# Recommender tower: embedding gathers, two pairwise interaction layers, three-layer top network

A Trainium2 kernel in raw Bass, and a series of changes to it. Each change is traced through the code, then its result is given.

The kernel handles 512 samples as 32 chunks, each one block of 128 samples by four embedding columns, with loops unrolled by two. Pool gathers embedding rows block by block. ScalarE and TensorE turn a chunk, SP shifts it through a DRAM scratch, and VectorE multiplies field pairs that TensorE contracts with `w0` into `cur_bank`. The result is split into high and low parts and multiplied by `w1`; ScalarE and VectorE scale the products by `x0`, Pool sums them in a tree, and VectorE folds them into `sum2`. Counting semaphores such as `paired`, `multiplied`, `for_act`, `mac`, `tree` and `folded` order the five engine programs, and preparation of the next chunks is placed at fixed slots of the current one.

## The inputs

The reference program's inputs, by name, type and shape:

~~~text
dense_ctx: float32 [512, 16]
ids: int32 [512, 32]
tbl_0: float32 [125000, 32]
tbl_1: float32 [1250, 32]
tbl_2: float32 [12500, 32]
tbl_3: float32 [12500, 32]
tbl_4: float32 [12500, 32]
tbl_5: float32 [12500, 32]
tbl_6: float32 [1250, 32]
tbl_7: float32 [1250, 32]
tbl_8: float32 [125000, 32]
tbl_9: float32 [1000, 32]
tbl_10: float32 [1250, 32]
tbl_11: float32 [1250, 32]
tbl_12: float32 [1000, 32]
tbl_13: float32 [125000, 32]
tbl_14: float32 [125000, 32]
tbl_15: float32 [125000, 32]
tbl_16: float32 [1250, 32]
tbl_17: float32 [1250, 32]
tbl_18: float32 [125000, 32]
tbl_19: float32 [125000, 32]
tbl_20: float32 [1250, 32]
tbl_21: float32 [12500, 32]
tbl_22: float32 [1000, 32]
tbl_23: float32 [12500, 32]
tbl_24: float32 [12500, 32]
tbl_25: float32 [1250, 32]
tbl_26: float32 [1000, 32]
tbl_27: float32 [1000, 32]
tbl_28: float32 [1000, 32]
tbl_29: float32 [1250, 32]
tbl_30: float32 [1000, 32]
tbl_31: float32 [1000, 32]
W_top1: float32 [272, 512]
b_top1: float32 [512]
W_top2: float32 [512, 256]
b_top2: float32 [256]
W_top3: float32 [256, 1]
L0_rec_filter_0: float32 [1, 1024, 128]
L0_rec_filter_1: float32 [1, 4096, 128]
~~~

## The kernel

This version passes the check below.

~~~python
from contextlib import ExitStack
import concourse.bass as bass
from concourse import mybir
FP32 = mybir.dt.float32
FP32R = mybir.dt.float32r
INT32 = mybir.dt.int32
ALU = mybir.AluOpType
ACT = mybir.ActivationFunctionType
B, F, D = 512, 32, 32
N1 = N2 = 128
DENSE, H1, H2 = 16, 512, 256
P = 128
BLOCKS = B // P
DC = 4
COLS = DC * P
CPB = D // DC
CHUNKS = BLOCKS * CPB
HG = COLS // N2
GROUPS = F // HG
EACH = GROUPS // 2
SLOTS = DC * GROUPS
SHIFTS = F // 2
COPIES = P // F
UNROLL = 2
CPAIRS = DC // 2
TREE = 3
TOTALS = 4
DVE_PAIR = {3: 0, 7: 1, 11: 2, 15: 3, 19: 4}
DVE_LOW16, DVE_LOW = 15, 27
PE_PRODUCT = {12: 1, 17: 0, 19: 2, 22: 3, 24: 4}
PRODUCT_ORDER = [1, 0, 2, 3, 4]
ACT_X0, ACT_HIGH16, ACT_HIGH = 1, 9, 25
ACT_TURN, PE_TURN, ACT_TURNED = 4, 8, 12
STEPS = 5
def dlrm_tower(nc, ids, tables, w0_ab, w0_ba, w0_half, w1, w_top1, b_top1, w_top2, b_top2, w_top3, dense_t,
               identity, parity, x0_dram, out):
    ctx = ExitStack()
    with ctx:
        def sb(name, shape, dt=FP32):
            return ctx.enter_context(nc.sbuf_tensor(name, shape, dt))
        def sem(name):
            return ctx.enter_context(nc.semaphore(name))
        ident = sb("ident", [P, P])
        ids_sb = sb("ids_sb", [P, BLOCKS, F], INT32)
        ids_next = sb("ids_next", [P, F], INT32)
        rows_next = sb("rows_next", [P, F, D])
        rows = sb("rows", [P, BLOCKS, F, D])
        x0 = [sb(f"x0_{i}", [P, F, DC]) for i in range(2)]
        turn_in = sb("turn_in", [P, DC * F])
        turned = sb("turned", [P, P])
        x4 = [sb(f"x4_{i}", [P, COLS]) for i in range(2)]
        shifts = [sb(f"shifts_{i}", [P, STEPS, COLS]) for i in range(2)]
        pair = [sb(f"pair_{i}", [P, COLS]) for i in range(3)]
        pair16 = sb("pair16", [P, COLS])
        pair16_hl = sb("pair16_hl", [P, COLS], FP32R)
        w0_sb = sb("w0_sb", [P, STEPS - 1, N1])
        w0_t = sb("w0_t", [P, STEPS - 1, N1])
        w0_half_sb = sb("w0_half_sb", [P, N1])
        w0_half_r = sb("w0_half_r", [P, N1], FP32R)
        w0_half_hl = sb("w0_half_hl", [P, N1], FP32R)
        parity_sb = sb("parity_sb", [P, 2])
        w1_sb = sb("w1_sb", [P, F, N2])
        w1_high = sb("w1_high", [P, F * N2], FP32R)
        w1_low = sb("w1_low", [P, F * N2], FP32R)
        cur_high = [sb(f"cur_high_{i}", [P, COLS], FP32R) for i in range(2)]
        cur_low = [sb(f"cur_low_{i}", [P, COLS], FP32R) for i in range(2)]
        sum1 = sb("sum1", [P, BLOCKS, DC, P])
        acc = sb("acc", [P, 4, 2, N2])
        parts = [[sb(f"parts_{i}{j}", [P, EACH * HG * N2]) for j in range(2)] for i in range(2)]
        half = sb("half", [P, 1024 + 512])
        left = [sb(f"left_{i}", [P, 2, 2, N2]) for i in range(TOTALS)]
        total = sb("total", [P, 2, N2])
        sum2 = sb("sum2", [P, BLOCKS, 2, N2])
        z2_rows = sb("z2_rows", [P, BLOCKS, N2])
        wt1 = sb("wt1", [P, 2, H1])
        wt1_dense = sb("wt1_dense", [DENSE, H1])
        wt2 = sb("wt2", [P, H1 // P, H2])
        wt3 = sb("wt3", [P, H2 // P])
        bt1 = sb("bt1", [P, H1 // P])
        bt2 = sb("bt2", [P, H2 // P])
        dense_sb = sb("dense_sb", [DENSE, B])
        z1 = sb("z1", [P, B])
        z1_half = sb("z1_half", [P, BLOCKS, 2, P])
        z2 = sb("z2", [P, B])
        free = w1_sb[:].rearrange("p h n -> p (h n)")
        a1 = free[:, 0:H1 // P * B].rearrange("p (k b) -> p k b", b=B)
        a2 = free[:, H1 // P * B:(H1 + H2) // P * B].rearrange("p (k b) -> p k b", b=B)
        y_sb = sb("y_sb", [1, B])
        bank = [ctx.enter_context(nc.psum_tensor(f"bank{i}", [P, COLS], FP32)) for i in range(8)]
        dve_bank, act_bank, cur_bank, turn_bank = bank[0:4], bank[4:6], bank[6], bank[7]
        ids_in = sem("ids_in")
        w1_in = sem("w1_in")
        w0_in = sem("w0_in")
        top_in = sem("top_in")
        zeroed = sem("zeroed")
        w1_high_done = sem("w1_high_done")
        w1_low_done = sem("w1_low_done")
        w0_done = sem("w0_done")
        w0_half_high = sem("w0_half_high")
        gathered = sem("gathered")
        ids_moved = sem("ids_moved")
        rows_ready = sem("rows_ready")
        x0_ready = sem("x0_ready")
        turn_ready = sem("turn_ready")
        transposed = sem("transposed")
        turned_ready = sem("turned_ready")
        written = sem("written")
        loaded = sem("loaded")
        paired = sem("paired")
        high16 = sem("high16")
        low16 = sem("low16")
        multiplied = sem("multiplied")
        cur_high_ready = sem("cur_high_ready")
        cur_low_ready = sem("cur_low_ready")
        for_dve = sem("for_dve")
        for_act = sem("for_act")
        mac = sem("mac")
        act_prod = sem("act_prod")
        tree = sem("tree")
        left_free = sem("left_free")
        folded = sem("folded")
        z1_step = sem("z1_step")
        z2_turned = sem("z2_turned")
        z2_ready = sem("z2_ready")
        top_product = sem("top_product")
        top_relu = sem("top_relu")
        y_ready = sem("y_ready")
        y_out = sem("y_out")
        block = ctx.enter_context(nc.Block())
        MACS = HG * EACH
        WRITES, LOADS = 2, 1 + STEPS
        def wait(eng, semaphore, value):
            if not isinstance(value, int) or value > 0:
                eng.wait_ge(semaphore, value)
        def block_of(chunk):
            if isinstance(chunk, int):
                return chunk // CPB
            return (chunk >> (CPB.bit_length() - 1)).with_bounds(min_val=0, max_val=BLOCKS - 1)
        def in_block(chunk):
            if isinstance(chunk, int):
                return chunk % CPB
            return (chunk & (CPB - 1)).with_bounds(min_val=0, max_val=CPB - 1)
        def body_loop(eng, body):
            body(0, True, False)
            with eng.Fori(1, CHUNKS // UNROLL - 1) as turn:
                body(turn * UNROLL, False, False)
            body(CHUNKS - UNROLL, False, True)
        @block.sync
        def _(sp):
            sp.dma_start(ids_sb[:], ids.rearrange("(k p) f -> p k f", p=P)).then_inc(ids_in, 16)
            sp.dma_start(ident[:], identity).then_inc(w0_in, 16)
            sp.dma_start(w0_sb[:], w0_ab).then_inc(w0_in, 16)
            sp.dma_start(w0_t[:], w0_ba).then_inc(w0_in, 16)
            sp.dma_start(w0_half_sb[:], w0_half).then_inc(w0_in, 16)
            sp.dma_start(parity_sb[:], parity).then_inc(w0_in, 16)
            sp.dma_start(w1_sb[:], w1.rearrange("(h m) n -> m h n", h=F)).then_inc(w1_in, 16)
            sp.dma_start(wt1[:], w_top1[0:2 * P, :].rearrange("(k p) n -> p k n", p=P)).then_inc(top_in, 16)
            sp.dma_start(wt1_dense[:], w_top1[2 * P:, :]).then_inc(top_in, 16)
            sp.dma_start(wt2[:], w_top2.rearrange("(k p) n -> p k n", p=P)).then_inc(top_in, 16)
            sp.dma_start(wt3[:], w_top3).then_inc(top_in, 16)
            sp.dma_start(bt1[:], b_top1).then_inc(top_in, 16)
            sp.dma_start(bt2[:], b_top2).then_inc(top_in, 16)
            sp.dma_start(dense_sb[:], dense_t).then_inc(top_in, 16)
            def shift_through_dram(c, u):
                sp.wait_ge(turned_ready, c + 1)
                wait(sp, loaded, (c - 1) * (LOADS * 16))
                to = x0_dram[u]
                for first_field, fields in ((0, F), (F, SHIFTS)):
                    if first_field > 0:
                        wait(sp, paired, (c - 1) * STEPS)
                    sp.dma_start(to[first_field:first_field + fields, :].rearrange("f (d b) -> (f d) b", d=DC),
                                 turned[0:fields * DC, :]).then_inc(written, 16)
                sp.wait_ge(written, (c + 1) * (WRITES * 16))
                def load(dst, first_field, field_step):
                    src = bass.AP(to.tensor, to.offset + first_field * COLS,
                                  [[COLS, F], [field_step * COLS, COPIES], [1, COLS]])
                    sp.dma_start(dst, src).then_inc(loaded, 16)
                load(x4[u][:], 0, 0)
                load(shifts[u][:, 0, :], SHIFTS, 0)
                for step in range(1, STEPS):
                    load(shifts[u][:, step, :], (step - 1) * COPIES, 1)
            shift_through_dram(0, 0)
            shift_through_dram(1, 1)
            def body(first_chunk, first, last):
                for u in range(UNROLL):
                    if not last:
                        shift_through_dram(first_chunk + u + 2, u)
            body_loop(sp, body)
            sp.wait_ge(y_ready, 1)
            sp.dma_start(out.rearrange("b o -> o b"), y_sb[:]).then_inc(y_out, 16)
            sp.wait_ge(y_out, 16)
        @block.gpsimd
        def _(pool):
            pool.wait_ge(ids_in, 16)
            for f in range(F):
                nc.gpsimd.indirect_dma_start(
                    out=rows[:, 0, f, :], out_offset=None, in_=tables[f],
                    in_offset=bass.IndirectOffsetOnAxis(ids_sb[:, 0, f:f + 1], 0)).then_inc(gathered, 16)
            def sum_parts(pair_no, t):
                tile = pair_no * 2 + t % 2
                src, width, at = parts[t // 2 % 2][t % 2], EACH * HG * N2 // 2, 0
                if t % 2 == 0:
                    pool.wait_ge(act_prod, (pair_no + 1) * (2 * EACH))
                    pool.wait_ge(mac, (pair_no + 1) * (2 * MACS))
                for level in range(TREE):
                    if level > 0:
                        pool.wait_ge(tree, tile * TREE + level)
                    if level == TREE - 1:
                        dst = left[t // 2 % TOTALS][:, t % 2, :, :].rearrange("p l n -> p (l n)")
                        pool.wait_ge(left_free, pair_no + 1)
                    else:
                        dst = half[:, at:at + width]
                    nc.gpsimd.tensor_tensor(dst, src[:, 0:width], src[:, width:2 * width],
                                            ALU.add).then_inc(tree, 1)
                    src, at, width = dst, at + width, width // 2
            tiles = CPB * DC
            rows_at = tiles - 2 * DC - 3
            EARLY = F * (tiles - 1 - rows_at) // tiles
            late = {t: [] for t in range(tiles)}
            for f in range(EARLY, F):
                late[(f - EARLY) * (rows_at - 1) // (F - EARLY)].append(f)
            for f in range(EARLY):
                late[rows_at + 1 + f * (tiles - 1 - rows_at) // EARLY].append(f)
            def gather(f):
                nc.gpsimd.indirect_dma_start(
                    out=rows_next[:, f, :], out_offset=None, in_=tables[f],
                    in_offset=bass.IndirectOffsetOnAxis(ids_next[:, f:f + 1], 0)).then_inc(gathered, 16)
            def fetch_ids(k):
                nc.gpsimd.tensor_copy(ids_next[:], ids_sb[:, bass.ds(k, 1), :].rearrange(
                    "p o f -> p (o f)")).then_inc(ids_moved, 1)
                pool.wait_ge(ids_moved, k)
            def block_body(k, next_block, one_after):
                for t in range(tiles):
                    sum_parts(k * (tiles // 2) + t // 2, t)
                    if next_block and t == rows_at:
                        pool.wait_ge(gathered, (k + 2) * (F * 16))
                        nc.gpsimd.tensor_copy(
                            rows[:, bass.ds(k + 1, 1), :, :].rearrange("p o f d -> p (o f d)"),
                            rows_next[:].rearrange("p f d -> p (f d)")).then_inc(rows_ready, 1)
                        if one_after:
                            fetch_ids(k + 2)
                            pool.wait_ge(rows_ready, k + 2)
                    if (next_block and t < rows_at) or (one_after and t > rows_at):
                        for f in late[t]:
                            gather(f)
            pool.wait_ge(gathered, F * 16)
            nc.gpsimd.memset(half[:, 0:1], 0.0).then_inc(rows_ready, 1)
            fetch_ids(1)
            for f in range(EARLY):
                gather(f)
            with pool.Fori(0, BLOCKS - 2) as k:
                block_body(k, True, True)
            block_body(BLOCKS - 2, True, False)
            block_body(BLOCKS - 1, False, False)
        def rows_of(c):
            return rows[:, bass.ds(block_of(c), 1), :, bass.ds(in_block(c) * DC, DC)].rearrange("p o f d -> p (o f) d")
        def act_x0_waits(act, c):
            wait(act, act_prod, (c - 1) * (2 * EACH * CPAIRS))
            wait(act, mac, (c - 1) * (2 * MACS * CPAIRS))
        def act_x0(act, c, u):
            nc.scalar.copy(x0[u][:], rows_of(c)).then_inc(x0_ready, 1)
        def act_turn_waits(act, c):
            act.wait_ge(rows_ready, block_of(c) + 1)
            wait(act, transposed, c)
        def act_turn(act, c):
            nc.scalar.copy(turn_in[:].rearrange("p (f d) -> p f d", d=DC), rows_of(c)).then_inc(turn_ready, 1)
        def act_turned(act, c):
            act.wait_ge(transposed, c + 1)
            wait(act, written, c * (WRITES * 16))
            nc.scalar.copy(turned[:], turn_bank[:, 0:P]).then_inc(turned_ready, 1)
        def act_high16(act, c):
            act.wait_ge(paired, c * STEPS + 1)
            wait(act, multiplied, (c - 1) * STEPS + 2)
            nc.scalar.copy(pair16_hl[:], pair16[:]).then_inc(high16, 1)
        def act_high(act, c, u):
            act.wait_ge(multiplied, (c + 1) * STEPS)
            wait(act, for_dve, (c - 1) * (2 * EACH * CPAIRS))
            nc.scalar.activation(cur_high[u][:], cur_bank[:], ACT.Relu).then_inc(cur_high_ready, 1)
        @block.scalar
        def _(act):
            act.wait_ge(w0_in, 5 * 16)
            nc.scalar.copy(w0_half_r[:], w0_half_sb[:]).then_inc(w0_half_high, 1)
            act.wait_ge(w1_in, 16)
            nc.scalar.copy(w1_high[:], w1_sb[:].rearrange("m h n -> m (h n)")).then_inc(w1_high_done, 1)
            act_turn_waits(act, 0)
            act_turn(act, 0)
            act_turned(act, 0)
            act_turn_waits(act, 1)
            act_turn(act, 1)
            act_turned(act, 1)
            act_x0(act, 0, 0)
            act_high16(act, 0)
            act_high(act, 0, 0)
            def body(first_chunk, first, last):
                for u in range(UNROLL):
                    c = first_chunk + u
                    for q in range(CPAIRS):
                        pair_no = c * CPAIRS + q
                        if q == 0:
                            act.wait_ge(x0_ready, c + 1)
                        wait(act, tree, (pair_no - 2) * (2 * TREE) + TREE + 1)
                        for e in range(EACH):
                            for ab in range(2):
                                slot = q * 2 * GROUPS + 4 * e + ab
                                if slot == ACT_X0 and not (last and u == UNROLL - 1):
                                    act_x0_waits(act, c + 1)
                                if slot == ACT_TURN and not last:
                                    act_turn_waits(act, c + 2)
                                act.wait_ge(for_act, (pair_no * EACH + e) * 2 + ab + 1)
                                for i in range(HG):
                                    h, at = 2 * e * HG + i, (e * HG + i) * N2
                                    ins = nc.scalar.activation(
                                        parts[q][ab][:, at:at + N2], act_bank[ab][:, i * N2:(i + 1) * N2],
                                        ACT.Copy, scale=x0[u][:, h, 2 * q + ab:2 * q + ab + 1])
                                ins.then_inc(act_prod, 1)
                                if slot == ACT_X0 and not (last and u == UNROLL - 1):
                                    act_x0(act, c + 1, 1 - u)
                                if slot == ACT_HIGH16 and not (last and u == UNROLL - 1):
                                    act_high16(act, c + 1)
                                if slot == ACT_HIGH and not (last and u == UNROLL - 1):
                                    act_high(act, c + 1, 1 - u)
                                if slot == ACT_TURN and not last:
                                    act_turn(act, c + 2)
                                if slot == ACT_TURNED and not last:
                                    act_turned(act, c + 2)
            body_loop(act, body)
            act.wait_ge(z2_turned, 1)
            nc.scalar.copy(z2[:], bank[0][:]).then_inc(z2_ready, 1)
            act.wait_ge(top_in, 7 * 16)
            for i in range(H1 // P):
                act.wait_ge(top_product, i + 1)
                nc.scalar.activation(a1[:, i, :], bank[1 + i][:], ACT.Relu,
                                     bias=bt1[:, i:i + 1]).then_inc(top_relu, 1)
            for i in range(H2 // P):
                act.wait_ge(top_product, H1 // P + i + 1)
                nc.scalar.activation(a2[:, i, :], bank[5 + i][:], ACT.Relu,
                                     bias=bt2[:, i:i + 1]).then_inc(top_relu, 1)
            act.wait_ge(top_product, H1 // P + H2 // P + 1)
            nc.scalar.copy(y_sb[:], bank[7][0:1, :]).then_inc(y_ready, 1)
        def dve_pair(dve, c, u, step):
            dve.wait_ge(loaded, (c + 1) * (LOADS * 16))
            if step == 0:
                wait(dve, low16, c)
                wait(dve, high16, c)
                dst = pair16
            else:
                before = {1: (c - 1) * STEPS + 5, 2: (c - 1) * STEPS + 3, 3: (c - 1) * STEPS + 4,
                          4: c * STEPS + 1}[step]
                wait(dve, multiplied, before)
                dst = pair[step % 3]
            nc.vector.tensor_tensor(dst[:], shifts[u][:, step, :], x4[u][:], ALU.mult).then_inc(paired, 1)
        def dve_low16(dve, c):
            dve.wait_ge(high16, c + 1)
            nc.vector.tensor_tensor(pair16_hl[P // 2:, :], pair16[P // 2:, :], pair16_hl[P // 2:, :].bitcast(FP32),
                                    ALU.subtract).then_inc(low16, 1)
        def dve_low(dve, c, u, k):
            dve.wait_ge(cur_high_ready, c + 1)
            wait(dve, for_dve, (c - 1) * (2 * EACH * CPAIRS))
            nc.vector.scalar_tensor_tensor(
                out=cur_low[u][:], in0=cur_bank[:], scalar=0.0, in1=cur_high[u][:].bitcast(FP32),
                op0=ALU.max, op1=ALU.subtract).then_inc(cur_low_ready, 1)
            s1 = sum1[:, bass.ds(k, 1), :, :].rearrange("p o d b -> p (o d b)")
            wait(dve, cur_low_ready, c * 2)
            nc.vector.scalar_tensor_tensor(
                out=s1, in0=cur_bank[:], scalar=0.0, in1=s1, op0=ALU.max, op1=ALU.add).then_inc(cur_low_ready, 1)
        def dve_fold(dve, pair_no, q4, k):
            dve.wait_ge(tree, (pair_no + 1) * (2 * TREE))
            wait(dve, folded, pair_no)
            nc.vector.tensor_tensor(total[:], left[q4][:, :, 0, :], left[q4][:, :, 1, :],
                                    ALU.add).then_inc(left_free, 1)
            dve.wait_ge(left_free, pair_no + TOTALS + 1)
            s2 = sum2[:, bass.ds(k, 1), :, :].rearrange("p o t n -> p (o t n)")
            nc.vector.scalar_tensor_tensor(
                out=s2, in0=total[:].rearrange("p t n -> p (t n)"), scalar=0.0, in1=s2, op0=ALU.max,
                op1=ALU.add).then_inc(folded, 1)
        @block.vector
        def _(dve):
            nc.vector.memset(sum1[:], 0.0).then_inc(zeroed, 1)
            nc.vector.memset(sum2[:], 0.0).then_inc(zeroed, 1)
            nc.vector.memset(total[:], 0.0).then_inc(left_free, TOTALS)
            dve.wait_ge(w0_in, 5 * 16)
            nc.vector.tensor_tensor(w0_sb[:], w0_sb[:], w0_t[:], ALU.add).then_inc(w0_done, 1)
            dve.wait_ge(w0_half_high, 1)
            dve.wait_ge(w0_done, 1)
            nc.vector.tensor_scalar(w0_t[:, 0, :], w0_half_sb[:], parity_sb[:, 0:1], None, ALU.mult).then_inc(w0_done, 1)
            dve.wait_ge(w0_done, 2)
            nc.vector.scalar_tensor_tensor(
                out=w0_half_hl[:], in0=w0_half_r[:].bitcast(FP32), scalar=parity_sb[:, 1:2], in1=w0_t[:, 0, :],
                op0=ALU.mult, op1=ALU.add).then_inc(w0_done, 1)
            dve.wait_ge(w1_high_done, 1)
            nc.vector.tensor_tensor(w1_low[:], w1_sb[:].rearrange("m h n -> m (h n)"), w1_high[:].bitcast(FP32),
                                    ALU.subtract).then_inc(w1_low_done, 1)
            dve.wait_ge(zeroed, 2)
            for step in range(STEPS):
                dve_pair(dve, 0, 0, step)
                if step == 1:
                    dve_low16(dve, 0)
            dve_low(dve, 0, 0, 0)
            def body(first_chunk, first, last):
                for u in range(UNROLL):
                    c = first_chunk + u
                    for q in range(CPAIRS):
                        pair_no = c * CPAIRS + q
                        for e in range(EACH):
                            dve.wait_ge(for_dve, (pair_no * EACH + e + 1) * 2)
                            for n in range(e * HG, (e + 1) * HG):
                                for ab in range(2):
                                    i, h = n % HG, (2 * e + 1) * HG + n % HG
                                    before = dst = acc[:, u * CPAIRS + q, ab, :]
                                    if n == 0:
                                        before = parts[q][ab][:, 0:N2]
                                        dve.wait_ge(act_prod, pair_no * (2 * EACH) + ab + 1)
                                    else:
                                        dve.wait_ge(mac, pair_no * (2 * MACS) + 2 * n + ab - 1)
                                    if n == MACS - 1:
                                        dst = parts[q][ab][:, 0:N2]
                                    nc.vector.scalar_tensor_tensor(
                                        out=dst, in0=dve_bank[e % 2 * 2 + ab][:, i * N2:(i + 1) * N2],
                                        scalar=x0[u][:, h, 2 * q + ab:2 * q + ab + 1], in1=before, op0=ALU.mult,
                                        op1=ALU.add).then_inc(mac, 1)
                            slot = q * 2 * GROUPS + 4 * e + 3
                            if e == EACH - 2 and not (first and u == 0):
                                dve_fold(dve, pair_no - CPAIRS, (u - 1) * CPAIRS % 4 + q, block_of(c - 1))
                            if last and u == UNROLL - 1:
                                continue
                            if slot == DVE_LOW16:
                                dve_low16(dve, c + 1)
                            if slot in DVE_PAIR:
                                dve_pair(dve, c + 1, 1 - u, DVE_PAIR[slot])
                            if slot == DVE_LOW:
                                dve_low(dve, c + 1, 1 - u, block_of(c + 1))
            body_loop(dve, body)
            for q in range(CPAIRS):
                dve_fold(dve, (CHUNKS - 1) * CPAIRS + q, CPAIRS + q, BLOCKS - 1)
            dve.wait_ge(folded, CHUNKS * CPAIRS)
            nc.vector.tensor_tensor(z2_rows[:], sum2[:, :, 0, :], sum2[:, :, 1, :], ALU.add).then_inc(z1_step, 1)
            dve.wait_ge(cur_low_ready, CHUNKS * 2)
            nc.vector.tensor_tensor(z1_half[:], sum1[:, :, 0:2, :], sum1[:, :, 2:4, :], ALU.add).then_inc(z1_step, 1)
            dve.wait_ge(z1_step, 2)
            nc.vector.tensor_tensor(z1[:].rearrange("p (k b) -> p k b", k=BLOCKS), z1_half[:, :, 0, :],
                                    z1_half[:, :, 1, :], ALU.add).then_inc(z1_step, 1)
        def pe_turn(pe, c):
            pe.wait_ge(turn_ready, c + 1)
            wait(pe, turned_ready, c)
            nc.tensor.transpose(turn_bank[:, 0:P], turn_in[:], ident[:]).then_inc(transposed, 1)
        def pe_product(pe, c, step):
            if step == PRODUCT_ORDER[0]:
                wait(pe, cur_low_ready, c * 2)
            if step == 0:
                pe.wait_ge(low16, c + 1)
                ins = nc.tensor.matmul(cur_bank[:], w0_half_hl[:], pair16_hl[:], start=False, stop=False)
            else:
                pe.wait_ge(paired, c * STEPS + step + 1)
                ins = nc.tensor.matmul(cur_bank[:], w0_sb[:, step - 1, :], pair[step % 3][:],
                                       start=step == PRODUCT_ORDER[0], stop=step == PRODUCT_ORDER[-1])
            ins.then_inc(multiplied, 1)
        @block.tensor
        def _(pe):
            pe.wait_ge(w0_in, 5 * 16)
            pe_turn(pe, 0)
            pe_turn(pe, 1)
            pe.wait_ge(w0_done, 3)
            for step in PRODUCT_ORDER:
                pe_product(pe, 0, step)
            pe.wait_ge(w1_low_done, 1)
            def body(first_chunk, first, last):
                for u in range(UNROLL):
                    c = first_chunk + u
                    for q in range(CPAIRS):
                        pair_no = c * CPAIRS + q
                        for g in range(GROUPS):
                            e = g // 2
                            for ab in range(2):
                                if g % 2 == 0:
                                    dst, ready = act_bank[ab], for_act
                                    wait(pe, act_prod, (pair_no * EACH + e - 1) * 2 + ab + 1)
                                else:
                                    dst, ready = dve_bank[e % 2 * 2 + ab], for_dve
                                    wait(pe, mac, (pair_no * EACH + e - 1) * (2 * HG))
                                t = 2 * q + ab
                                cols, fields = slice(t * P, (t + 1) * P), slice(g * COLS, (g + 1) * COLS)
                                slot = q * 2 * GROUPS + 2 * g + ab
                                if slot == 0:
                                    pe.wait_ge(cur_high_ready, c + 1)
                                nc.tensor.matmul(dst[:], cur_high[u][:, cols], w1_high[:, fields],
                                                 start=True, stop=False)
                                nc.tensor.matmul(dst[:], cur_high[u][:, cols], w1_low[:, fields],
                                                 start=False, stop=False)
                                if slot == 0:
                                    pe.wait_ge(cur_low_ready, c * 2 + 1)
                                nc.tensor.matmul(dst[:], cur_low[u][:, cols], w1_high[:, fields],
                                                 start=False, stop=True).then_inc(ready, 1)
                                if slot in PE_PRODUCT and not (last and u == UNROLL - 1):
                                    pe_product(pe, c + 1, PE_PRODUCT[slot])
                                if slot == PE_TURN and not last:
                                    pe_turn(pe, c + 2)
            body_loop(pe, body)
            pe.wait_ge(z1_step, 1)
            for k in range(BLOCKS):
                last = nc.tensor.transpose(bank[0][:, k * P:(k + 1) * P], z2_rows[:, k, :], ident[:])
            last.then_inc(z2_turned, 1)
            pe.wait_ge(top_in, 7 * 16)
            pe.wait_ge(z1_step, 3)
            pe.wait_ge(act_prod, CHUNKS * DC * EACH)
            for i in range(H1 // P):
                n = slice(i * P, (i + 1) * P)
                nc.tensor.matmul(bank[1 + i][:], wt1[:, 0, n], z1[:], start=True, stop=False)
                nc.tensor.matmul(bank[1 + i][:], wt1_dense[:, n], dense_sb[:], start=False, stop=False)
                if i == 0:
                    pe.wait_ge(z2_ready, 1)
                nc.tensor.matmul(bank[1 + i][:], wt1[:, 1, n], z2[:], start=False, stop=True).then_inc(top_product, 1)
            for i in range(H2 // P):
                for k in range(H1 // P):
                    if i == 0:
                        pe.wait_ge(top_relu, k + 1)
                    ins = nc.tensor.matmul(bank[5 + i][:], wt2[:, k, i * P:(i + 1) * P], a1[:, k, :],
                                           start=k == 0, stop=k == H1 // P - 1)
                ins.then_inc(top_product, 1)
            for k in range(H2 // P):
                pe.wait_ge(top_relu, H1 // P + k + 1)
                ins = nc.tensor.matmul(bank[7][0:1, :], wt3[:, k:k + 1], a2[:, k, :], start=k == 0,
                                       stop=k == H2 // P - 1)
            ins.then_inc(top_product, 1)
def kernel(**inputs):
    import numpy as np
    import concourse.bacc as bacc
    from concourse.bass_utils import run_bass_kernel_spmd
    f0 = np.asarray(inputs["L0_rec_filter_0"]).reshape(F, F, N1)
    h, shift = np.arange(F)[:, None], np.arange(SHIFTS)[None, :]
    partner = (h + shift) % F
    def by_step(w):
        w = w.reshape(F, STEPS - 1, COPIES, N1).transpose(0, 2, 1, 3)
        return np.ascontiguousarray(w.reshape(P, STEPS - 1, N1))
    back = f0[partner, h]
    back[:, 0] = 0
    low_h = np.arange(F) % SHIFTS
    both = np.stack([f0[low_h, low_h + SHIFTS]] * 2 + [f0[low_h + SHIFTS, low_h]] * 2, axis=1)
    odd = np.arange(P) % 2
    arrays = {
        "ids_dram": np.ascontiguousarray(inputs["ids"]),
        "w0_ab_dram": by_step(f0[h, partner]),
        "w0_ba_dram": by_step(back),
        "w0_half_dram": np.ascontiguousarray(both.reshape(P, N1)),
        "parity_dram": np.stack([odd, 1 - 2 * odd], axis=1).astype(np.float32),
        "w1_dram": np.asarray(inputs["L0_rec_filter_1"]).reshape(F * N1, N2),
        "w_top1_dram": np.asarray(inputs["W_top1"]),
        "b_top1_dram": np.ascontiguousarray(np.asarray(inputs["b_top1"]).reshape(H1 // P, P).T),
        "w_top2_dram": np.asarray(inputs["W_top2"]),
        "b_top2_dram": np.ascontiguousarray(np.asarray(inputs["b_top2"]).reshape(H2 // P, P).T),
        "w_top3_dram": np.ascontiguousarray(np.asarray(inputs["W_top3"]).reshape(H2 // P, P).T),
        "dense_dram": np.ascontiguousarray(np.asarray(inputs["dense_ctx"]).T),
        "identity_dram": np.eye(P, dtype=np.float32),
    }
    for f in range(F):
        arrays[f"table_{f}_dram"] = np.asarray(inputs[f"tbl_{f}"])
    nc = bacc.Bacc("TRN2", target_bir_lowering=False, num_devices=1)
    ap = {n: nc.dram_tensor(n, a.shape, mybir.dt.from_np(a.dtype), kind="ExternalInput").ap()
          for n, a in arrays.items()}
    out = nc.dram_tensor("y_dram", (B, 1), FP32, kind="ExternalOutput").ap()
    x0_dram = nc.dram_tensor("x0_scratch", (2, F + SHIFTS, COLS), FP32, kind="Internal").ap()
    dlrm_tower(nc, ap["ids_dram"], [ap[f"table_{f}_dram"] for f in range(F)], ap["w0_ab_dram"], ap["w0_ba_dram"],
               ap["w0_half_dram"], ap["w1_dram"], ap["w_top1_dram"], ap["b_top1_dram"], ap["w_top2_dram"],
               ap["b_top2_dram"], ap["w_top3_dram"], ap["dense_dram"], ap["identity_dram"], ap["parity_dram"],
               x0_dram, out)
    r = run_bass_kernel_spmd(nc, [arrays], core_ids=[0])
    return r.results[0]["y_dram"]
~~~

## The check

Each version is built for the chip and then run in the instruction-level simulator with its race detector on. The run must end, and the outputs must be finite and agree with the reference within bounds. A version can fail by a data race (a PSUM bank conflict among them), a semaphore race, a deadlock, NaN or inf, wrong values, a read of memory that it has not written, or a refusal by the build. The simulator fills memory that was never written with NaN and refuses most reads of bytes that still belong to an earlier tile.

## Change 1, to the kernel above

~~~diff
--- before.py
+++ after.py
@@ -23,8 +23,7 @@
 COPIES = P // F
 UNROLL = 2
 CPAIRS = DC // 2
-TREE = 3
-TOTALS = 4
+TREE = 4
 DVE_PAIR = {3: 0, 7: 1, 11: 2, 15: 3, 19: 4}
 DVE_LOW16, DVE_LOW = 15, 27
 PE_PRODUCT = {12: 1, 17: 0, 19: 2, 22: 3, 24: 4}
@@ -67,9 +66,8 @@
         sum1 = sb("sum1", [P, BLOCKS, DC, P])
         acc = sb("acc", [P, 4, 2, N2])
         parts = [[sb(f"parts_{i}{j}", [P, EACH * HG * N2]) for j in range(2)] for i in range(2)]
-        half = sb("half", [P, 1024 + 512])
-        left = [sb(f"left_{i}", [P, 2, 2, N2]) for i in range(TOTALS)]
-        total = sb("total", [P, 2, N2])
+        half = sb("half", [P, 1024 + 512 + 256])
+        total = [sb(f"total_{i}", [P, 2, N2]) for i in range(4)]
         sum2 = sb("sum2", [P, BLOCKS, 2, N2])
         z2_rows = sb("z2_rows", [P, BLOCKS, N2])
         wt1 = sb("wt1", [P, 2, H1])
@@ -117,7 +115,6 @@
         mac = sem("mac")
         act_prod = sem("act_prod")
         tree = sem("tree")
-        left_free = sem("left_free")
         folded = sem("folded")
         z1_step = sem("z1_step")
         z2_turned = sem("z2_turned")
@@ -206,8 +203,8 @@
                     if level > 0:
                         pool.wait_ge(tree, tile * TREE + level)
                     if level == TREE - 1:
-                        dst = left[t // 2 % TOTALS][:, t % 2, :, :].rearrange("p l n -> p (l n)")
-                        pool.wait_ge(left_free, pair_no + 1)
+                        dst = total[t // 2 % 4][:, t % 2, :]
+                        wait(pool, folded, pair_no - 3)
                     else:
                         dst = half[:, at:at + width]
                     nc.gpsimd.tensor_tensor(dst, src[:, 0:width], src[:, width:2 * width],
@@ -215,43 +212,33 @@
                     src, at, width = dst, at + width, width // 2
             tiles = CPB * DC
             rows_at = tiles - 2 * DC - 3
-            EARLY = F * (tiles - 1 - rows_at) // tiles
-            late = {t: [] for t in range(tiles)}
-            for f in range(EARLY, F):
-                late[(f - EARLY) * (rows_at - 1) // (F - EARLY)].append(f)
-            for f in range(EARLY):
-                late[rows_at + 1 + f * (tiles - 1 - rows_at) // EARLY].append(f)
-            def gather(f):
-                nc.gpsimd.indirect_dma_start(
-                    out=rows_next[:, f, :], out_offset=None, in_=tables[f],
-                    in_offset=bass.IndirectOffsetOnAxis(ids_next[:, f:f + 1], 0)).then_inc(gathered, 16)
-            def fetch_ids(k):
-                nc.gpsimd.tensor_copy(ids_next[:], ids_sb[:, bass.ds(k, 1), :].rearrange(
-                    "p o f -> p (o f)")).then_inc(ids_moved, 1)
-                pool.wait_ge(ids_moved, k)
-            def block_body(k, next_block, one_after):
+            spots = {}
+            for f in range(F):
+                spots.setdefault(f * (rows_at - 1) // F, []).append(f)
+            def block_body(k, more):
+                if more:
+                    pool.wait_ge(gathered, (k + 1) * F * 16)
+                    nc.gpsimd.tensor_copy(ids_next[:], ids_sb[:, bass.ds(k + 1, 1), :].rearrange(
+                        "p o f -> p (o f)")).then_inc(ids_moved, 1)
+                    pool.wait_ge(ids_moved, k + 1)
+                    pool.wait_ge(rows_ready, k + 1)
                 for t in range(tiles):
                     sum_parts(k * (tiles // 2) + t // 2, t)
-                    if next_block and t == rows_at:
-                        pool.wait_ge(gathered, (k + 2) * (F * 16))
+                    for f in spots.get(t, []) if more else []:
+                        nc.gpsimd.indirect_dma_start(
+                            out=rows_next[:, f, :], out_offset=None, in_=tables[f],
+                            in_offset=bass.IndirectOffsetOnAxis(ids_next[:, f:f + 1], 0)).then_inc(gathered, 16)
+                    if more and t == rows_at:
+                        pool.wait_ge(gathered, (k + 2) * F * 16)
                         nc.gpsimd.tensor_copy(
                             rows[:, bass.ds(k + 1, 1), :, :].rearrange("p o f d -> p (o f d)"),
                             rows_next[:].rearrange("p f d -> p (f d)")).then_inc(rows_ready, 1)
-                        if one_after:
-                            fetch_ids(k + 2)
-                            pool.wait_ge(rows_ready, k + 2)
-                    if (next_block and t < rows_at) or (one_after and t > rows_at):
-                        for f in late[t]:
-                            gather(f)
             pool.wait_ge(gathered, F * 16)
             nc.gpsimd.memset(half[:, 0:1], 0.0).then_inc(rows_ready, 1)
-            fetch_ids(1)
-            for f in range(EARLY):
-                gather(f)
-            with pool.Fori(0, BLOCKS - 2) as k:
-                block_body(k, True, True)
-            block_body(BLOCKS - 2, True, False)
-            block_body(BLOCKS - 1, False, False)
+            block_body(0, True)
+            with pool.Fori(1, BLOCKS - 1) as k:
+                block_body(k, True)
+            block_body(BLOCKS - 1, False)
         def rows_of(c):
             return rows[:, bass.ds(block_of(c), 1), :, bass.ds(in_block(c) * DC, DC)].rearrange("p o f d -> p (o f) d")
         def act_x0_waits(act, c):
@@ -366,18 +353,14 @@
         def dve_fold(dve, pair_no, q4, k):
             dve.wait_ge(tree, (pair_no + 1) * (2 * TREE))
             wait(dve, folded, pair_no)
-            nc.vector.tensor_tensor(total[:], left[q4][:, :, 0, :], left[q4][:, :, 1, :],
-                                    ALU.add).then_inc(left_free, 1)
-            dve.wait_ge(left_free, pair_no + TOTALS + 1)
             s2 = sum2[:, bass.ds(k, 1), :, :].rearrange("p o t n -> p (o t n)")
             nc.vector.scalar_tensor_tensor(
-                out=s2, in0=total[:].rearrange("p t n -> p (t n)"), scalar=0.0, in1=s2, op0=ALU.max,
+                out=s2, in0=total[q4][:].rearrange("p t n -> p (t n)"), scalar=0.0, in1=s2, op0=ALU.max,
                 op1=ALU.add).then_inc(folded, 1)
         @block.vector
         def _(dve):
             nc.vector.memset(sum1[:], 0.0).then_inc(zeroed, 1)
             nc.vector.memset(sum2[:], 0.0).then_inc(zeroed, 1)
-            nc.vector.memset(total[:], 0.0).then_inc(left_free, TOTALS)
             dve.wait_ge(w0_in, 5 * 16)
             nc.vector.tensor_tensor(w0_sb[:], w0_sb[:], w0_t[:], ALU.add).then_inc(w0_done, 1)
             dve.wait_ge(w0_half_high, 1)
~~~

The change has the Pool engine sum each tile down four levels straight into one of four `total` buffers, dropping `left` and `left_free`, and issues each block's gathers within the block before. Two things are to be checked: whether the `folded` wait in `sum_parts` keeps a `total` buffer until `dve_fold` has read it, and whether `gathered` and `rows_ready` protect `ids_next` and `rows_next` from early reuse.

Each `parts` tile holds 2048 columns, so the levels are 1024, 512, 256 and 128 wide: three fill `half` to column 1792 and the fourth writes `total[t // 2 % 4]`. A pair reuses the buffer of the pair four before. `wait(pool, folded, pair_no - 3)` needs folds 0 to `pair_no - 4`, each counted by the instruction that reads `total[q4]`. `dve_fold` awaits `tree` at `(pair_no + 1) * (2 * TREE)`, two tiles of four levels. Fold `pair_no - 4` runs within pair `pair_no - 2`, so Pool's wait is fed.

At the head of `block_body(k, True)` the issued gathers number 32(k + 1), and the first `gathered` wait needs 16 from each, so none still reads `ids_next`. `rows_ready` is 1 from the `memset`, and block `k - 1`'s copy makes it `k + 1`, so its wait finds `rows_next` copied out. The 32 new gathers fall at t = 0 to 19; at t = 21 the second `gathered` wait covers them before `rows_next` is read.

Verdict: it passes the check.

Result: the version passed the check.

## Change 2, on top of change 1

~~~diff
--- before.py
+++ after.py
@@ -162,9 +162,8 @@
                 sp.wait_ge(turned_ready, c + 1)
                 wait(sp, loaded, (c - 1) * (LOADS * 16))
                 to = x0_dram[u]
-                for first_field, fields in ((0, F), (F, SHIFTS)):
-                    if first_field > 0:
-                        wait(sp, paired, (c - 1) * STEPS)
+                for fields in (F, SHIFTS):
+                    first_field = 0 if fields == F else F
                     sp.dma_start(to[first_field:first_field + fields, :].rearrange("f (d b) -> (f d) b", d=DC),
                                  turned[0:fields * DC, :]).then_inc(written, 16)
                 sp.wait_ge(written, (c + 1) * (WRITES * 16))
~~~

The change rewrites the write loop of `shift_through_dram` and drops its wait on `paired` before the second write to the DRAM scratch. Two things are to be checked: whether the loads into `x4[u]` and `shifts[u]` still come after `dve_pair` has read them for chunk `c - 2`, and whether both writes cover the same rows of `x0_dram[u]` only after earlier loads have read them.

For chunks 0 and 1 the dropped value `(c - 1) * STEPS` is not positive and was skipped. From chunk 2 on, `sp.wait_ge(turned_ready, c + 1)` is met by the `act_turned` at slot 12 of the scalar body for chunk c-2. Earlier in that body, at slot 9, `act_high16` for chunk c-1 waited for `paired` at 5(c-1)+1. The Trainium skill's PSUM page calls the ScalarE and VectorE queues strict FIFO, so all five `dve_pair` steps of chunk c-2 have read `x4[u]` and `shifts[u]` before SP writes or loads.

The loop still yields rows 0:32 and 32:48, which are disjoint and hold every row the loads read. That `paired` count also includes step 0 of chunk c-1, which waited for `loaded` at 96c. Six loads of 16 make 96 per chunk, and chunk c's loads are not yet issued, so every load through chunk c-1 has landed. `x0_dram[u]`, last read for chunk c-2, is free. The `written` wait then puts both writes before the new loads.

Verdict: it passes the check.

Result: the version passed the check.

## Change 3, on top of change 1

~~~diff
--- before.py
+++ after.py
@@ -300,6 +300,7 @@
                                         parts[q][ab][:, at:at + N2], act_bank[ab][:, i * N2:(i + 1) * N2],
                                         ACT.Copy, scale=x0[u][:, h, 2 * q + ab:2 * q + ab + 1])
                                 ins.then_inc(act_prod, 1)
+                                slot = q * 2 * GROUPS + 4 * e + ab
                                 if slot == ACT_X0 and not (last and u == UNROLL - 1):
                                     act_x0(act, c + 1, 1 - u)
                                 if slot == ACT_HIGH16 and not (last and u == UNROLL - 1):
@@ -364,7 +365,6 @@
             dve.wait_ge(w0_in, 5 * 16)
             nc.vector.tensor_tensor(w0_sb[:], w0_sb[:], w0_t[:], ALU.add).then_inc(w0_done, 1)
             dve.wait_ge(w0_half_high, 1)
-            dve.wait_ge(w0_done, 1)
             nc.vector.tensor_scalar(w0_t[:, 0, :], w0_half_sb[:], parity_sb[:, 0:1], None, ALU.mult).then_inc(w0_done, 1)
             dve.wait_ge(w0_done, 2)
             nc.vector.scalar_tensor_tensor(
~~~

The change computes `slot` a second time in the scalar body and removes the wait for `w0_done` at 1 before the vector `tensor_scalar`. Two things are to be checked: whether the recomputed `slot` equals the one that chose the waits before the activations, and whether the add into `w0_sb` has finished reading `w0_t` before `tensor_scalar` writes `w0_t[:, 0, :]`.

The scalar loop sets `slot` to `q * 2 * GROUPS + 4 * e + ab` before its waits. The new line repeats this expression after the `for i in range(HG)` loop, which assigns `h`, `at` and `ins` and leaves `q`, `e` and `ab` alone. The value is unchanged, and slots 0 to 29 still pick the same steps.

`nc.vector.tensor_tensor(w0_sb[:], w0_sb[:], w0_t[:], ALU.add)` reads all four 128-column parts of `w0_t`, and its completion raises `w0_done` to 1. The next wait is now for `w0_half_high`, which the scalar copy of `w0_half_sb` raises after waiting for `w0_in` alone; it says nothing about the add. `tensor_scalar` then writes `w0_t[:, 0, :]`, columns that the add reads. The wait for `w0_done` at 2 stands after this write.

Both instructions share the Vector queue, but the Trainium skill's VectorE page says the gap between Vector instructions is not a data-visibility fence. No semaphore orders the add's read before the overwrite, which is a data race on `w0_t`.

Verdict: it fails with a data race.

Result: the version failed with a data race.

~~~text
RaceCondition: Single-core race (core 0)
WRITE(w0_t) without proper synchronization with prior op READ(w0_t) which is DVE instruction #3, but this WRITE is only synchronized with DVE instructions through #0.
Prior Instruction I-2636 : DVE TensorTensor wait:S[w0_in]>=80 out=[dt.float32@w0_sb_set:[[512, 128], [1, 512]]] in=[dt.float32@w0_sb_set:[[512, 128], [1, 512]], dt.float32@w0_t_set:[[512, 128], [1, 512]]] op=AluOpType.add  update:S[w0_done]++1
[cut]
~~~
